# A change to a kernel

A Trainium2 kernel in raw Bass. Each change is traced through the code before it is run; then its result is given, and at the end why.

## The inputs

From the reference program:

~~~python
kernel_name = 'mk_conv_seq_d1_conv_nchw256_124839'
_drawn_inputs = setup_inputs
def setup_inputs(seed: int = 0):
    np.random.seed(seed)
    _w = jnp.asarray
    def _rec_inputs():
        import jax
        import jax.numpy as jnp
        _gk = jax.random.key(seed)
        x = 7.22e-05 + 1 * jax.random.normal(jax.random.fold_in(_gk, 1), (32, 256, 32, 32), jnp.float32)
        return x
    x = _rec_inputs()
    def _L0_conv_setup():
        import jax, jax.numpy as jnp
        import numpy as np
        EPS = 1e-05
        GROUPS = 8
        def group_norm(x, w, b):
            B, C, H, W = x.shape
            xg = x.reshape(B, GROUPS, C // GROUPS, H, W)
            mu = xg.mean(axis=(2, 3, 4), keepdims=True)
            var = xg.var(axis=(2, 3, 4), keepdims=True)
            xn = ((xg - mu) * jax.lax.rsqrt(var + EPS)).reshape(B, C, H, W)
            return xn * w[None, :, None, None] + b[None, :, None, None]
        key = jax.random.key(seed)
        ks = jax.random.split(key, 6)
        B, C, H, W = (32, 256, 32, 32)
        x = jax.random.normal(ks[0], (B, C, H, W), dtype=jnp.float32)
        norm_w = jnp.ones((C,), dtype=jnp.float32)
        norm_b = jnp.zeros((C,), dtype=jnp.float32)
        qkv_w = jax.random.normal(ks[1], (3 * C, C), dtype=jnp.float32) * C ** (-0.5)
        proj_w = jax.random.normal(ks[2], (C, C), dtype=jnp.float32) * C ** (-0.5)
        proj_b = jnp.zeros((C,), dtype=jnp.float32)
        return {'x': x, 'norm_w': norm_w, 'norm_b': norm_b, 'qkv_w': qkv_w, 'proj_w': proj_w, 'proj_b': proj_b}
    _L0_conv_all = _L0_conv_setup()
    _L0_conv_in = {k: v for k, v in _L0_conv_all.items() if k in ('norm_w', 'norm_b', 'qkv_w', 'proj_w', 'proj_b', )}
    del _L0_conv_all
    return {
        "x": x,
        "L0_conv_norm_w": _L0_conv_in["norm_w"],
        "L0_conv_norm_b": _L0_conv_in["norm_b"],
        "L0_conv_qkv_w": _L0_conv_in["qkv_w"],
        "L0_conv_proj_w": _L0_conv_in["proj_w"],
        "L0_conv_proj_b": _L0_conv_in["proj_b"],
    }
def setup_inputs(seed=0):
    import zlib
    import numpy as np
    out = dict(_drawn_inputs(seed))
    spreads = {'L0_conv_norm_w': (1.0, 0.2), 'L0_conv_norm_b': (0.0, 0.1), 'L0_conv_proj_b': (0.0, 0.1)}
    factors = {}
    for name, (base, spread) in spreads.items():
        noise = np.random.default_rng([zlib.crc32(name.encode()), seed]).standard_normal(out[name].shape)
        drawn = base * np.exp(spread * noise) if base else spread * noise
        out[name] = jnp.asarray(drawn.astype(out[name].dtype))
    for name, factor in factors.items():
        out[name] = (out[name] * factor).astype(out[name].dtype)
    return out
~~~

## The kernel

This version passes the check below. Lines that stand in the diff are not repeated here, as marked.

~~~python
from contextlib import ExitStack
import concourse.bass as bass
from concourse import mybir
ALU = mybir.AluOpType
ACT = mybir.ActivationFunctionType
AX_X = mybir.AxisListType.X
F32 = mybir.dt.float32
F32R = mybir.dt.float32r
P = 128
GROUPS = 8
EPS = 1e-5
# ... lines 12 to 18 stand in the diff
    return not isinstance(value, int) or 0 <= value < end
def attention_block(nc, x, norm_w, norm_b, qkv_w, proj_w, proj_b, out):
# ... lines 21 to 26 stand in the diff
    GROUP = C // GROUPS
    OT = 3 * C // P
    LAST = B * STEPS
    assert KB == STEPS and HALVES == 2 and CT == 2 and P % GROUP == 0 and B % 2 == 0
    x_v = x.rearrange("b (t p) n -> b p t n", p=P)
    x_half = x.rearrange("b (t p) (h n) -> b h p t n", p=P, h=HALVES)
    out_half = out.rearrange("b (t p) (h n) -> b h p t n", p=P, h=HALVES)
    with ExitStack() as ctx:
        def sb(name, shape, dt=F32):
            return ctx.enter_context(nc.sbuf_tensor(name, shape, dt))
        def ps(name, shape):
# ... lines 38 to 46 stand in the diff
        valw_lo = sb("valw_lo", [P, CT, C], F32R)
        gain_w = sb("gain_w", [P, CT])
        gain_b = sb("gain_b", [P, CT])
        out_b = sb("out_b", [P, CT])
        ident = sb("ident", [P, P])
        group_mean = sb("group_mean", [P, P])
        minus_half = sb("minus_half", [P, CT])
        x_sb = sb("x_sb", [P, 2, CT, N])
        bn = sb("bn", [P, CT, HALVES, 6])
        chan = sb("chan", [P, CT, 2])
        mu = sb("mu", [P, 2, CT])
        dev = sb("dev", [P, CT])
        dev2 = sb("dev2", [P, CT])
        spread = sb("spread", [P, CT])
        var_eps = sb("var_eps", [P, CT])
        rstd = sb("rstd", [P, CT])
        gain = sb("gain", [P, CT])
        h_hi = sb("h_hi", [P, 2, CT, N], F32R)
        h_lo = sb("h_lo", [P, 2, CT, N], F32R)
        mix_hi = sb("mix_hi", [P, CT, N], F32R)
        mix_lo = sb("mix_lo", [P, CT, N], F32R)
        val_hi = sb("val_hi", [P, KB, C], F32R)
        val_lo = sb("val_lo", [P, KB, C], F32R)
        neg_max = sb("neg_max", [P, 2])
        row_sum = sb("row_sum", [P, 2])
        row_inv = sb("row_inv", [P, 2])
        probs = sb("probs", [P, 2, N])
# ... lines 74 to 81 stand in the diff
        proj_loaded = sem("proj_loaded")
        vectors_loaded = sem("vectors_loaded")
        x_loaded = [sem("x_loaded_even"), sem("x_loaded_odd")]
        again_loaded = [sem("again_loaded_0"), sem("again_loaded_1")]
        stored = [sem("stored_0"), sem("stored_1")]
        zeroed = sem("zeroed")
        ident_ready = sem("ident_ready")
        half_ready = sem("half_ready")
        mean_zeroed = sem("mean_zeroed")
        const_ready = sem("const_ready")
        projT_done = sem("projT_done")
        projT_ready = sem("projT_ready")
        mixw_done = sem("mixw_done")
        valw_done = sem("valw_done")
        fold_hi = sem("fold_hi")
        fold_lo = sem("fold_lo")
        bn_ready = sem("bn_ready")
        chan_ready = sem("chan_ready")
        mean_done = sem("mean_done")
        dev_ready = sem("dev_ready")
        dev2_ready = sem("dev2_ready")
        spread_ready = sem("spread_ready")
        var_done = sem("var_done")
        var_ready = sem("var_ready")
        rstd_ready = sem("rstd_ready")
        gain_ready = sem("gain_ready")
        centred = sem("centred")
        h_hi_ready = sem("h_hi_ready")
        h_ready = sem("h_ready")
        task_done = sem("task_done")
        task_hi = sem("task_hi")
        task_lo = sem("task_lo")
        scores_done = sem("scores_done")
# ... lines 115 to 140 stand in the diff
                first = eng.snap(pair * (2 * STEPS))
                for odd in range(2):
# ... lines 143 to 149 stand in the diff
            def load_x(b, odd):
                sp.dma_start(x_sb[:, odd], x_v[b]).then_inc(x_loaded[odd], DMA_INC)
            load_x(0, 0)
            sp.dma_start(qkv_rows[:], qkv_w.rearrange("(t p) c -> p t c", p=P)).then_inc(qkv_loaded, DMA_INC)
            sp.dma_start(proj_rows[:], proj_w.rearrange("(t p) c -> p t c", p=P)).then_inc(proj_loaded, DMA_INC)
            for tile, vector in ((gain_w, norm_w), (gain_b, norm_b), (out_b, proj_b)):
                sp.dma_start(tile[:], vector.rearrange("(t p) -> p t", p=P),
                             allow_slow_non_contiguous=True).then_inc(vectors_loaded, DMA_INC)
            load_x(1, 1)
            def load_again(b, half):
                if positive(b):
                    sp.wait_ge(stored[half], DMA_INC * b)
                sp.dma_start(y[:, half], x_half[b, half]).then_inc(again_loaded[half], DMA_INC)
# ... lines 163 to 180 stand in the diff
        def _(pool):
            nc.gpsimd.memset(ident[:], 0.0).then_inc(zeroed, 1)
            pool.wait_ge(zeroed, 1)
            nc.gpsimd.affine_select(out=ident[:], in_=ident[:], compare_op=ALU.not_equal, fill=1.0, base=0,
                                    pattern=[[-1, P]], channel_multiplier=1).then_inc(ident_ready, 1)
            def deviation(c):
                pool.wait_ge(var_ready, c + 1)
                if positive(c):
                    pool.wait_ge(gain_ready, c)
# ... lines 190 to 210 stand in the diff
                    act.wait_ge(centred, CT * c + t + 1)
# ... lines 212 to 236 stand in the diff
            nc.vector.memset(group_mean[:], 0.0).then_inc(mean_zeroed, 1)
            dve.wait_ge(mean_zeroed, 1)
            for k in range(P // GROUP):
                members = slice(k * GROUP, (k + 1) * GROUP)
                nc.vector.memset(group_mean[members, members], 1.0 / GROUP).then_inc(const_ready, 1)
            def channel_stats(c, odd, pair, t):
                if t == 0:
                    dve.wait_ge(x_loaded[odd], DMA_INC * (pair + 1))
                for k in range(HALVES):
                    nc.vector.bn_stats(bn[:, t, k], x_sb[:, odd, t, k * BANK:(k + 1) * BANK]).then_inc(bn_ready, 1)
                before = held(dve, c)
                all_stats = held(dve, HALVES * (CT * c + t + 1))
                dve.wait_ge(x_loaded[0], DMA_INC)
                if t == 0 and positive(c):
                    dve.wait_ge(spread_ready, before)
                dve.wait_ge(bn_ready, all_stats)
                nc.vector.bn_aggr(chan[:, t], bn[:, t]).then_inc(chan_ready, 1)
            def group_stats(c, odd, ps_mean):
                dve.wait_ge(mean_done, c + 1)
                nc.vector.tensor_tensor(dev[:], chan[:, :, 0], ps_mean, ALU.subtract).then_inc(dev_ready, 1)
                nc.vector.tensor_copy(mu[:, odd], ps_mean).then_inc(dev_ready, 1)
                dve.wait_ge(dev_ready, 2 * (c + 1))
                nc.vector.tensor_tensor(dev2[:], dev[:], dev[:], ALU.mult).then_inc(dev2_ready, 1)
                dve.wait_ge(dev2_ready, c + 1)
                nc.vector.tensor_tensor(spread[:], dev2[:], chan[:, :, 1], ALU.add).then_inc(spread_ready, 1)
            def group_var(c, ps_var):
                dve.wait_ge(var_done, c + 1)
                if positive(c):
                    dve.wait_ge(rstd_ready, c)
                nc.vector.tensor_scalar(var_eps[:], ps_var, EPS, None, ALU.add).then_inc(var_ready, 1)
            def centre(c, odd):
                dve.wait_ge(vectors_loaded, 3 * DMA_INC)
                dve.wait_ge(rstd_ready, c + 1)
                nc.vector.tensor_tensor(gain[:], rstd[:], gain_w[:], ALU.mult).then_inc(gain_ready, 1)
                dve.wait_ge(gain_ready, c + 1)
                for t in range(CT):
                    nc.vector.tensor_scalar(x_sb[:, odd, t], x_sb[:, odd, t], mu[:, odd, t:t + 1],
                                            gain[:, t:t + 1], ALU.subtract, ALU.mult).then_inc(centred, 1)
            def norm_low(c, odd, t):
                dve.wait_ge(h_hi_ready, CT * c + t + 1)
# ... lines 277 to 304 stand in the diff
                for t in range(CT):
                    nc.vector.scalar_tensor_tensor(y[:, half, t], ps_out[:, t], out_b[:, t:t + 1], y[:, half, t],
# ... lines 307 to 348 stand in the diff
                (w_hi, w_lo), (m_hi, m_lo) = weights, moving
                nc.tensor.matmul(dst, w_hi, m_hi, start=start, stop=False)
                nc.tensor.matmul(dst, w_hi, m_lo, start=False, stop=False)
                return nc.tensor.matmul(dst, w_lo, m_hi, start=False, stop=stop)
            pe.wait_ge(ident_ready, 1)
            pe.wait_ge(proj_loaded, DMA_INC)
# ... lines 355 to 372 stand in the diff
                pe.wait_ge(chan_ready, CT * (c + 1))
                nc.tensor.matmul(dst, group_mean[:], chan[:, :, 0], start=True, stop=True).then_inc(mean_done, 1)
# ... lines 375 to 456 stand in the diff
                        last = split_product(ps_out[:, t], (val_hi[:, m, chans], val_lo[:, m, chans]),
# ... lines 458 to 470 stand in the diff
    import concourse.bacc as _bacc
    from concourse import mybir as _mybir
    from concourse.bass_utils import run_bass_kernel_spmd as _run
    nc = _bacc.Bacc("TRN2", target_bir_lowering=False, num_devices=1)
    arrays, args = {}, []
    shape = inputs["x"].shape
    for name in _INS:
        a = _np.ascontiguousarray(inputs[name])
        if name == "x":
            a = a.reshape(shape[0], shape[1], shape[2] * shape[3])
        arrays[f"in_{name}_dram"] = a
        args.append(nc.dram_tensor(f"in_{name}_dram", a.shape, _mybir.dt.from_np(a.dtype), kind="ExternalInput").ap())
    flat = (shape[0], shape[1], shape[2] * shape[3])
    args.append(nc.dram_tensor("out_dram", flat, _mybir.dt.float32, kind="ExternalOutput").ap())
    attention_block(nc, *args)
    r = _run(nc, [arrays], core_ids=[0])
    return r.results[0]["out_dram"].reshape(shape)
~~~

## The check

Each version is built for the chip and then run in the instruction-level simulator with its race detector on. The run must end, and the outputs must be finite and agree with the reference within bounds. A version can fail by a data race, a semaphore race, a deadlock, NaN or inf, wrong values, a read of memory that it has not written, or a refusal by the build. The simulator fills memory that was never written with NaN and refuses most reads of bytes that still belong to an earlier tile. The race detector takes semaphore waits and drains, with what follows from them, as order. Queue order serves between TensorE's matmuls and transposes, except in the row-tile case below; on another engine it does not order a compute instruction's write after an earlier compute instruction's read, whatever the distance. It also counts as data races, when nothing orders them, two engines on one PSUM bank and 32-partition quadrant, reads included; two matmuls from different row tiles of one tiling mode into one bank and quadrant; and two Pool instructions in which different Q7 cores both read or both write the same 16 partitions, the cores being counted from each operand's start partition. A wait on an engine's compute instruction covers its earlier compute instructions. Most reads of SBUF or PSUM bytes last written under another tensor's name are refused, padding included.

## Change 1, to the kernel above

~~~diff
--- before.py
+++ after.py
@@ -12,7 +12,6 @@
 DMA_INC = 16
 BANK = 512
 STEPS = 8
-PV_LAG = 5
 def positive(count):
     return not isinstance(count, int) or count > 0
 def within(value, end):
@@ -21,6 +20,8 @@
     B, C, N = x.shape
     CT = C // P
     KB = N // P
+    Q = 32
+    QUARTERS = P // Q
     HALVES = N // BANK
     QB = BANK // P
     SCALE = float(C) ** -0.5
@@ -38,9 +39,12 @@
             return ctx.enter_context(nc.psum_tensor(name, shape, F32))
         def sem(name):
             return ctx.enter_context(nc.semaphore(name))
-        qkv_rows = sb("qkv_rows", [P, OT, C])
-        proj_rows = sb("proj_rows", [P, CT, C])
-        projT = sb("projT", [P, CT, C])
+        flipped = sb("flipped", [P, 2, 2, N])
+        moved = sb("moved", [P, 2, 2, QUARTERS, N // QUARTERS])
+        qkv_rows = flipped[:].rearrange("p a b n -> p (a b n)")[:, 0:OT * C].rearrange("p (t c) -> p t c", c=C)
+        first_rows = moved[:].rearrange("p a b s n -> p (a b s n)")[:, 0:2 * CT * C].rearrange("p (t c) -> p t c", c=C)
+        proj_rows = first_rows[:, 0:CT]
+        projT = first_rows[:, CT:2 * CT]
         mixw_hi = sb("mixw_hi", [P, CT, C], F32R)
         mixw_lo = sb("mixw_lo", [P, CT, C], F32R)
         valw_hi = sb("valw_hi", [P, CT, C], F32R)
@@ -74,8 +78,8 @@
         pT_hi = sb("pT_hi", [P, HALVES, KB, BANK], F32R)
         pT_lo = sb("pT_lo", [P, HALVES, KB, BANK], F32R)
         y = sb("y", [P, HALVES, CT, BANK])
-        ps_scores = ps("ps_scores", [P, N])
-        ps_turn = ps("ps_turn", [P, KB, P])
+        ps_scores = ps("ps_scores", [P, 2, N])
+        ps_fold = ps_scores[:, 1].rearrange("p (w t c) -> p w t c", w=2, t=CT)
         ps_task = ps("ps_task", [P, 2, BANK])
         ps_out = ps("ps_out", [P, CT, BANK])
         qkv_loaded = sem("qkv_loaded")
@@ -115,26 +119,40 @@
         max_ready = sem("max_ready")
         exp_done = sem("exp_done")
         inv_ready = sem("inv_ready")
-        probs_ready = sem("probs_ready")
-        turn_done = sem("turn_done")
+        scaled = sem("scaled")
+        flip_ready = sem("flip_ready")
+        pair_moved = [sem(f"pair_moved_{k}") for k in range(STEPS // 2)]
         pT_hi_ready = sem("pT_hi_ready")
         pT_lo_ready = sem("pT_lo_ready")
         pv_done = sem("pv_done")
         y_ready = sem("y_ready")
-        def tasks(g):
-            return g + 3
-        def task_target(i, mix, val):
-            if i < 2 or i >= 6:
-                half = 1 if i < 2 else 0
-                return mix[:, i % 2, half * BANK:(half + 1) * BANK]
-            return val[:, 2 * (i - 2):2 * (i - 2) + 2]
-        def turned(pT, blk):
-            return pT[:, blk // QB, :, (blk % QB) * P:(blk % QB + 1) * P]
+        TASKS = [(0, "last", 3), (1, "mix", (0, 1)), (2, "mix", (1, 1)), (5, "values", 0), (5, "next", (0, 0)),
+                 (6, "values", 1), (6, "next", (1, 0)), (7, "values", 2)]
+        def tasks_of(b, i):
+            exists = {"last": positive(b) and within(b - 1, B), "mix": within(b, B), "values": within(b, B),
+                      "next": within(b + 1, B)}
+            return [(k, kind, arg) for k, (at, kind, arg) in enumerate(TASKS) if at == i and exists[kind]]
+        def task_count(g, i, k):
+            return (g - i) + k + 2
+        def task_target(kind, arg, mix, val):
+            if kind in ("mix", "next"):
+                tile, half = arg
+                return mix[:, tile, half * BANK:(half + 1) * BANK]
+            return val[:, 2 * arg:2 * arg + 2]
+        def turned(pT, i):
+            blk = i % STEPS
+            return pT[:, blk // QB, :, (blk % QB) * P:(blk % QB + 1) * P].rearrange("p j (s r) -> p j s r", r=Q)
+        def arrived(i):
+            blk = i % STEPS
+            return moved[:, blk // 2 % 2, blk % 2].rearrange("p s (j r) -> p j s r", r=Q)
         def held(eng, count):
             if not isinstance(count, int):
                 eng.compute_val(count)
             return count
-        def over_images(eng, image, tail):
+        def over_steps(eng, step):
+            def image(b, odd, g, pair):
+                for i in range(STEPS):
+                    step(b, i, g + i, odd, pair)
             for b in range(2):
                 image(b, b, b * STEPS, 0)
             with eng.Fori(1, B // 2 - 1) as pair:
@@ -143,7 +161,8 @@
                     image(pair * 2 + odd, odd, first + odd * STEPS, pair)
             for b in range(B - 2, B):
                 image(b, b % 2, b * STEPS, b // 2)
-            tail(B, 0, B * STEPS, B // 2)
+            for i in range(STEPS + 1):
+                step(B + i // STEPS, i % STEPS, B * STEPS + i, i // STEPS, (B + i // STEPS) // 2)
         block = ctx.enter_context(nc.Block())
         @block.sync
         def _(sp):
@@ -163,18 +182,30 @@
             def store(b, half):
                 sp.wait_ge(y_ready, CT * (HALVES * b + half + 1))
                 sp.dma_start(out_half[b, half], y[:, half]).then_inc(stored[half], DMA_INC)
-            def image(b, odd, g, pair):
-                if within(b + 2, B):
+            def step(b, i, g, odd, pair):
+                if i == 0 and within(b + 2, B):
                     sp.wait_ge(h_ready, CT * (b + 1))
                     load_x(b + 2, odd)
-                for half in range(HALVES):
-                    if positive(b):
-                        store(b - 1, half)
-                    load_again(b, half)
-            def tail(b, odd, g, pair):
-                for half in range(HALVES):
-                    store(b - 1, half)
-            over_images(sp, image, tail)
+                if i % 2 == 1 and within(g, LAST):
+                    sp.wait_ge(flip_ready, g + 1)
+                    if positive(g - 3):
+                        sp.wait_ge(pT_lo_ready, g - 3)
+                    at = i // 2 % 2
+                    for s in range(QUARTERS):
+                        for d in range(QUARTERS):
+                            sp.dma_start(moved[d * Q:(d + 1) * Q, at, :, s],
+                                         flipped[s * Q:(s + 1) * Q, at, :, d * (N // QUARTERS):(d + 1) * (N // QUARTERS)]
+                                         ).then_inc(pair_moved[i // 2], DMA_INC)
+                if i == 2 and positive(b - 1):
+                    store(b - 2, 1)
+                if i == 2 and positive(b) and within(b - 1, B):
+                    load_again(b - 1, 1)
+                if i == 6 and positive(b):
+                    store(b - 1, 0)
+                if i == 6 and within(b, B):
+                    load_again(b, 0)
+            over_steps(sp, step)
+            store(B - 1, 1)
             for half in range(HALVES):
                 sp.wait_ge(stored[half], DMA_INC * B)
         @block.gpsimd
@@ -190,21 +221,21 @@
                 nc.gpsimd.tensor_tensor(rstd[:], var_eps[:], minus_half[:], ALU.pow).then_inc(rstd_ready, 1)
             pool.wait_ge(half_ready, 1)
             deviation(0)
-            def image(b, odd, g, pair):
-                if within(b + 1, B):
+            def step(b, i, g, odd, pair):
+                if i == 1 and within(b + 1, B):
                     deviation(b + 1)
-            over_images(pool, image, lambda *_: None)
+            over_steps(pool, step)
         @block.scalar
         def _(act):
             act.wait_ge(projT_done, 1)
-            nc.scalar.copy(projT[:], ps_scores[:, 0:CT * C]).then_inc(projT_ready, 1)
+            nc.scalar.copy(projT, ps_scores[:, 0, 0:CT * C]).then_inc(projT_ready, 1)
             act.wait_ge(mixw_done, 1)
-            nc.scalar.mul(mixw_hi[:], ps_turn[:, 0:4], SCALE).then_inc(fold_hi, 1)
+            nc.scalar.mul(mixw_hi[:], ps_fold[:, 0], SCALE).then_inc(fold_hi, 1)
             act.wait_ge(valw_done, 1)
-            nc.scalar.copy(valw_hi[:], ps_turn[:, 4:8]).then_inc(fold_hi, 1)
-            def task_high(b, i, g):
-                act.wait_ge(task_done, tasks(g))
-                nc.scalar.copy(task_target(i, mix_hi, val_hi), ps_task[:, i % 2]).then_inc(task_hi, 1)
+            nc.scalar.copy(valw_hi[:], ps_fold[:, 1]).then_inc(fold_hi, 1)
+            def task_high(g, i, k, kind, arg):
+                act.wait_ge(task_done, task_count(g, i, k))
+                nc.scalar.copy(task_target(kind, arg, mix_hi, val_hi), ps_task[:, k % 2]).then_inc(task_hi, 1)
             def norm_high(c, odd):
                 act.wait_ge(vectors_loaded, 3 * DMA_INC)
                 for t in range(CT):
@@ -212,25 +243,25 @@
                     nc.scalar.activation(h_hi[:, odd, t], x_sb[:, odd, t], ACT.Identity,
                                          bias=gain_b[:, t:t + 1]).then_inc(h_hi_ready, 1)
             norm_high(0, 0)
-            task_high(-1, 6, -2)
-            task_high(-1, 7, -1)
-            def step(b, i, g, odd):
-                if within(g - 1, LAST):
-                    act.wait_ge(turn_done, g)
-                    blk = (i - 1) % STEPS
-                    nc.scalar.copy(turned(pT_hi, blk), ps_turn[:]).then_inc(pT_hi_ready, 1)
+            for tile in range(CT):
+                task_high(0, 0, tile - 1, "next", (tile, 0))
+            def step(b, i, g, odd, pair):
+                s = i % 2
+                if within(g - 4, LAST):
+                    pairs = (g - 4 - (i - 4) % STEPS) * (QUARTERS * QUARTERS * DMA_INC // STEPS)
+                    act.wait_ge(pair_moved[(i - 4) % STEPS // 2], pairs + QUARTERS * QUARTERS * DMA_INC)
+                    nc.scalar.copy(turned(pT_hi, i - 4), arrived(i - 4)).then_inc(pT_hi_ready, 1)
                 if within(g, LAST):
                     act.wait_ge(max_ready, g + 1)
-                    nc.scalar.activation(probs[:, i % 2], ps_scores[:], ACT.Exp, bias=neg_max[:, i % 2:i % 2 + 1],
-                                         accum_out=row_sum[:, i % 2:i % 2 + 1]).then_inc(exp_done, 1)
-                if within(g + 2, LAST):
-                    task_high(b, i, g)
+                    nc.scalar.activation(probs[:, s], ps_scores[:, s], ACT.Exp, bias=neg_max[:, s:s + 1],
+                                         accum_out=row_sum[:, s:s + 1]).then_inc(exp_done, 1)
+                    act.wait_ge(inv_ready, g + 1)
+                    nc.scalar.mul(probs[:, s], probs[:, s], row_inv[:, s:s + 1]).then_inc(scaled, 1)
+                for k, kind, arg in tasks_of(b, i):
+                    task_high(g, i, k, kind, arg)
                 if i == 2 and within(b + 1, B):
                     norm_high(b + 1, 1 - odd)
-            def image(b, odd, g, pair):
-                for i in range(STEPS):
-                    step(b, i, g + i, odd)
-            over_images(act, image, lambda b, odd, g, pair: step(b, 0, g, odd))
+            over_steps(act, step)
         @block.vector
         def _(dve):
             nc.vector.memset(minus_half[:], -0.5).then_inc(half_ready, 1)
@@ -277,28 +308,28 @@
                 nc.vector.scalar_tensor_tensor(h_lo[:, odd, t], x_sb[:, odd, t], gain_b[:, t:t + 1],
                                                h_hi[:, odd, t].bitcast(F32), ALU.add,
                                                ALU.subtract).then_inc(h_ready, 1)
-            def task_low(b, i, g):
-                dve.wait_ge(task_hi, tasks(g))
-                nc.vector.tensor_tensor(task_target(i, mix_lo, val_lo), ps_task[:, i % 2],
-                                        task_target(i, mix_hi, val_hi).bitcast(F32), ALU.subtract).then_inc(task_lo, 1)
+            def task_low(g, i, k, kind, arg):
+                dve.wait_ge(task_hi, task_count(g, i, k))
+                nc.vector.tensor_tensor(task_target(kind, arg, mix_lo, val_lo), ps_task[:, k % 2],
+                                        task_target(kind, arg, mix_hi, val_hi).bitcast(F32),
+                                        ALU.subtract).then_inc(task_lo, 1)
             for t in range(CT):
                 channel_stats(0, 0, 0, t)
             group_stats(0, 0, ps_out[:, 0, 0:CT])
             group_var(0, ps_out[:, 1, 0:CT])
             dve.wait_ge(fold_hi, 1)
-            nc.vector.scalar_tensor_tensor(mixw_lo[:], ps_turn[:, 0:4], SCALE, mixw_hi[:].bitcast(F32),
+            nc.vector.scalar_tensor_tensor(mixw_lo[:], ps_fold[:, 0], SCALE, mixw_hi[:].bitcast(F32),
                                            ALU.mult, ALU.subtract).then_inc(fold_lo, 1)
             dve.wait_ge(fold_hi, 2)
-            nc.vector.tensor_tensor(valw_lo[:], ps_turn[:, 4:8], valw_hi[:].bitcast(F32),
+            nc.vector.tensor_tensor(valw_lo[:], ps_fold[:, 1], valw_hi[:].bitcast(F32),
                                     ALU.subtract).then_inc(fold_lo, 1)
             centre(0, 0)
             for t in range(CT):
                 norm_low(0, 0, t)
             for t in range(CT):
                 channel_stats(1, 1, 0, t)
-            task_low(-1, 6, -2)
-            task_low(-1, 7, -1)
-            group_stats(1, 1, ps_task[:, 0, 0:CT])
+            for tile in range(CT):
+                task_low(0, 0, tile - 1, "next", (tile, 0))
             def residual(b, half):
                 dve.wait_ge(pv_done, HALVES * b + half + 1)
                 dve.wait_ge(again_loaded[half], DMA_INC * (b + 1))
@@ -307,42 +338,38 @@
                                                    ALU.add, ALU.add).then_inc(y_ready, 1)
             def step(b, i, g, odd, pair):
                 s = i % 2
+                if i == 0 and positive(b - 1):
+                    residual(b - 2, 1)
+                if i == 4 and positive(b) and within(b - 1, B):
+                    residual(b - 1, 0)
                 if within(g, LAST):
                     dve.wait_ge(scores_done, g + 1)
-                    nc.vector.tensor_reduce(neg_max[:, s:s + 1], ps_scores[:], AX_X, ALU.max,
+                    nc.vector.tensor_reduce(neg_max[:, s:s + 1], ps_scores[:, s], AX_X, ALU.max,
                                             negate=True).then_inc(max_ready, 1)
-                if within(g - 1, LAST):
-                    blk = (i - 1) % STEPS
-                    dve.wait_ge(pT_hi_ready, g)
-                    nc.vector.tensor_tensor(turned(pT_lo, blk), ps_turn[:], turned(pT_hi, blk).bitcast(F32),
+                if within(g - 4, LAST):
+                    dve.wait_ge(pT_hi_ready, g - 3)
+                    nc.vector.tensor_tensor(turned(pT_lo, i - 4), arrived(i - 4), turned(pT_hi, i - 4).bitcast(F32),
                                             ALU.subtract).then_inc(pT_lo_ready, 1)
                 if within(g, LAST):
                     dve.wait_ge(exp_done, g + 1)
                     nc.vector.reciprocal(row_inv[:, s:s + 1], row_sum[:, s:s + 1]).then_inc(inv_ready, 1)
-                    dve.wait_ge(inv_ready, g + 1)
-                    nc.vector.tensor_scalar(probs[:, s], probs[:, s], row_inv[:, s:s + 1], None,
-                                            ALU.mult).then_inc(probs_ready, 1)
-                if within(g + 2, LAST):
-                    task_low(b, i, g)
+                if i == 2 and within(b + 1, B):
+                    centre(b + 1, 1 - odd)
+                if i == 3 and within(b + 1, B):
+                    for t in range(CT):
+                        norm_low(b + 1, 1 - odd, t)
+                if i in (5, 7) and within(b + 2, B):
+                    channel_stats(b + 2, odd, pair + 1, (i - 5) // 2)
+                if within(g, LAST):
+                    dve.wait_ge(scaled, g + 1)
+                    nc.vector.transpose(flipped[:, i // 2 % 2, s], probs[:, s]).then_inc(flip_ready, 1)
+                for k, kind, arg in tasks_of(b, i):
+                    task_low(g, i, k, kind, arg)
                 if i == 0 and within(b + 1, B):
-                    group_var(b + 1, ps_task[:, 1, 0:CT])
-                if i in (0, 4) and positive(b):
-                    residual(b - 1, i // 4)
+                    group_stats(b + 1, 1 - odd, ps_task[:, 1, 0:CT])
                 if i == 1 and within(b + 1, B):
-                    centre(b + 1, 1 - odd)
-                if i in (2, 3) and within(b + 1, B):
-                    norm_low(b + 1, 1 - odd, i - 2)
-                if i in (5, 6) and within(b + 2, B):
-                    channel_stats(b + 2, odd, pair + 1, i - 5)
-                if i == 7 and within(b + 2, B):
-                    group_stats(b + 2, odd, ps_task[:, 0, 0:CT])
-            def image(b, odd, g, pair):
-                for i in range(STEPS):
-                    step(b, i, g + i, odd, pair)
-            def tail(b, odd, g, pair):
-                for i in range(PV_LAG):
-                    step(b, i, g + i, odd, pair)
-            over_images(dve, image, tail)
+                    group_var(b + 1, ps_task[:, 0, 0:CT])
+            over_steps(dve, step)
         @block.tensor
         def _(pe):
             def split_product(dst, weights, moving, start, stop):
@@ -355,18 +382,18 @@
             for k in range(CT):
                 for t in range(CT):
                     at = k * C + t * P
-                    last = nc.tensor.transpose(ps_scores[:, at:at + P], proj_rows[:, t, k * P:(k + 1) * P], ident[:])
+                    last = nc.tensor.transpose(ps_scores[:, 0, at:at + P], proj_rows[:, t, k * P:(k + 1) * P], ident[:])
             last.then_inc(projT_done, 1)
             pe.wait_ge(qkv_loaded, DMA_INC)
             for c in range(CT):
                 for t in range(CT):
-                    last = nc.tensor.matmul(ps_turn[:, 2 * c:2 * c + 2], qkv_rows[:, t, c * P:(c + 1) * P],
+                    last = nc.tensor.matmul(ps_fold[:, 0, c], qkv_rows[:, t, c * P:(c + 1) * P],
                                             qkv_rows[:, CT + t], start=(t == 0), stop=(t == CT - 1))
             last.then_inc(mixw_done, 1)
             pe.wait_ge(projT_ready, 1)
             for c in range(CT):
                 for t in range(CT):
-                    last = nc.tensor.matmul(ps_turn[:, 4 + 2 * c:6 + 2 * c], qkv_rows[:, 2 * CT + t, c * P:(c + 1) * P],
+                    last = nc.tensor.matmul(ps_fold[:, 1, c], qkv_rows[:, 2 * CT + t, c * P:(c + 1) * P],
                                             projT[:, t], start=(t == 0), stop=(t == CT - 1))
             last.then_inc(valw_done, 1)
             def mean_over_groups(c, dst):
@@ -375,82 +402,41 @@
             def var_over_groups(c, dst):
                 pe.wait_ge(spread_ready, c + 1)
                 nc.tensor.matmul(dst, group_mean[:], spread[:], start=True, stop=True).then_inc(var_done, 1)
-            def task(b, i, g, odd):
-                bank = ps_task[:, i % 2]
-                if i < 2 or i >= 6:
-                    half = 1 if i < 2 else 0
+            def task(k, kind, arg, odd):
+                bank = ps_task[:, k % 2]
+                if kind in ("mix", "next"):
+                    tile, half = arg
+                    chans = slice(tile * P, (tile + 1) * P)
                     cols = slice(half * BANK, (half + 1) * BANK)
                     for k in range(CT):
-                        chans = slice((i % 2) * P, (i % 2 + 1) * P)
                         last = split_product(bank, (mixw_hi[:, k, chans], mixw_lo[:, k, chans]),
                                              (h_hi[:, odd, k, cols], h_lo[:, odd, k, cols]), k == 0, k == CT - 1)
                 else:
                     for m in range(2):
-                        keys = slice((2 * (i - 2) + m) * P, (2 * (i - 2) + m + 1) * P)
+                        keys = slice((2 * arg + m) * P, (2 * arg + m + 1) * P)
                         for k in range(CT):
                             last = split_product(bank[:, m * C:(m + 1) * C],
                                                  (h_hi[:, odd, k, keys], h_lo[:, odd, k, keys]),
                                                  (valw_hi[:, k], valw_lo[:, k]), k == 0, k == CT - 1)
                 last.then_inc(task_done, 1)
+            def keys_by_quarter(h, odd, k, half):
+                return h[:, odd, k].rearrange("p (j d a) -> p d j a", d=QUARTERS, a=Q)[:, 2 * half:2 * half + 2]
             pe.wait_ge(const_ready, P // GROUP)
             mean_over_groups(0, ps_out[:, 0, 0:CT])
             var_over_groups(0, ps_out[:, 1, 0:CT])
             pe.wait_ge(fold_lo, 2)
             pe.wait_ge(h_ready, CT)
-            task(-1, 6, -2, 0)
-            task(-1, 7, -1, 0)
-            pe.wait_ge(task_lo, 1)
-            mean_over_groups(1, ps_task[:, 0, 0:CT])
-            def step(b, i, g, odd):
-                if within(g, LAST):
-                    if i == 0:
-                        pe.wait_ge(task_lo, tasks(g - 1))
-                    if i == 4:
-                        pe.wait_ge(task_lo, tasks(g - 3))
-                    if positive(g):
-                        pe.wait_ge(exp_done, g)
-                    q = slice(i * P, (i + 1) * P)
-                    for half in range(HALVES):
-                        cols = slice(half * BANK, (half + 1) * BANK)
-                        for k in range(CT):
-                            last = split_product(ps_scores[:, cols], (mix_hi[:, k, q], mix_lo[:, k, q]),
-                                                 (h_hi[:, odd, k, cols], h_lo[:, odd, k, cols]), k == 0, k == CT - 1)
-                    last.then_inc(scores_done, 1)
-                if within(g - 1, LAST):
-                    pe.wait_ge(probs_ready, g)
-                    if positive(g - 1):
-                        pe.wait_ge(pT_lo_ready, g - 1)
-                    for m in range(KB):
-                        last = nc.tensor.transpose(ps_turn[:, m], probs[:, (i - 1) % 2, m * P:(m + 1) * P], ident[:])
-                    last.then_inc(turn_done, 1)
-                if i == 0 and within(b + 1, B):
-                    pe.wait_ge(task_lo, tasks(g - 1))
-                    var_over_groups(b + 1, ps_task[:, 1, 0:CT])
-                if i == 7 and within(b + 2, B):
-                    pe.wait_ge(task_lo, tasks(g - 1))
-                    mean_over_groups(b + 2, ps_task[:, 0, 0:CT])
-                if within(g + 2, LAST):
-                    pe.wait_ge(task_lo, tasks(g - 2))
-                    if i == 0 and within(b + 1, B):
-                        pe.wait_ge(dev_ready, 2 * (b + 2))
-                    if i == 1 and within(b + 1, B):
-                        pe.wait_ge(var_ready, b + 2)
-                    if i == 6:
-                        pe.wait_ge(h_ready, CT * (b + 2))
-                    task(b, i, g, 1 - odd if i >= 6 else odd)
-                products(b, i, g)
+            for tile in range(CT):
+                task(tile - 1, "next", (tile, 0), 0)
             def products(b, i, g):
-                if not within(g - PV_LAG, LAST):
-                    return
-                quarter = (i - PV_LAG) % QB
-                half = 1 if PV_LAG - QB <= i < PV_LAG else 0
+                half, quarter = i // QB, i % QB
                 if quarter == 0:
-                    pe.wait_ge(pT_lo_ready, g - 1)
-                    done = CT * (HALVES * b + (half if half == 0 else -1))
-                    if positive(done):
-                        pe.wait_ge(y_ready, done)
+                    pe.wait_ge(pT_lo_ready, g - 4)
+                    if positive(HALVES * (b - 1) + half):
+                        pe.wait_ge(y_ready, CT * (HALVES * (b - 1) + half))
                 if half == 0:
-                    pe.wait_ge(task_lo, tasks(g - 3))
+                    k = [k for k, (_, kind, arg) in enumerate(TASKS) if kind in ("values", "last") and arg == quarter][0]
+                    pe.wait_ge(task_lo, task_count(g, i, k) - (0 if k == 0 else STEPS))
                 for m in range(2 * quarter, 2 * quarter + 2):
                     for t in range(CT):
                         chans = slice(t * P, (t + 1) * P)
@@ -458,13 +444,41 @@
                                              (pT_hi[:, half, m], pT_lo[:, half, m]), m == 0, m == KB - 1)
                 if quarter == QB - 1:
                     last.then_inc(pv_done, 1)
-            def image(b, odd, g, pair):
-                for i in range(STEPS):
-                    step(b, i, g + i, odd)
-            def tail(b, odd, g, pair):
-                for i in range(PV_LAG):
-                    step(b, i, g + i, odd)
-            over_images(pe, image, tail)
+            def step(b, i, g, odd, pair):
+                s = i % 2
+                if within(g, LAST):
+                    if i == 0:
+                        pe.wait_ge(task_lo, g if positive(g) else CT)
+                    if i == 4:
+                        pe.wait_ge(task_lo, task_count(g, i, 2))
+                    if positive(g - 1):
+                        pe.wait_ge(exp_done, g - 1)
+                    q = slice(i * P, (i + 1) * P)
+                    for half in range(HALVES):
+                        for k in range(CT):
+                            last = split_product(ps_scores[:, s, half * BANK:(half + 1) * BANK],
+                                                 (mix_hi[:, k, q], mix_lo[:, k, q]),
+                                                 (keys_by_quarter(h_hi, odd, k, half),
+                                                  keys_by_quarter(h_lo, odd, k, half)), k == 0, k == CT - 1)
+                    last.then_inc(scores_done, 1)
+                for k, kind, arg in tasks_of(b, i):
+                    pe.wait_ge(task_lo, task_count(g, i, k) - 2)
+                    if k == 1 and within(b + 1, B):
+                        pe.wait_ge(dev_ready, 2 * (b + 2))
+                    if k == 2 and within(b + 1, B):
+                        pe.wait_ge(var_ready, b + 2)
+                    if kind == "next":
+                        pe.wait_ge(h_ready, CT * (b + 2))
+                    task(k, kind, arg, odd if kind in ("mix", "values") else 1 - odd)
+                if i == 0 and within(b + 1, B):
+                    pe.wait_ge(task_lo, task_count(g, i, -1))
+                    mean_over_groups(b + 1, ps_task[:, 1, 0:CT])
+                if i == 1 and within(b + 1, B):
+                    pe.wait_ge(task_lo, task_count(g, i, 0))
+                    var_over_groups(b + 1, ps_task[:, 0, 0:CT])
+                if within(g - STEPS, LAST):
+                    products(b, i, g)
+            over_steps(pe, step)
 _INS = ["x", "L0_conv_norm_w", "L0_conv_norm_b", "L0_conv_qkv_w", "L0_conv_proj_w", "L0_conv_proj_b"]
 def kernel(**inputs):
     import numpy as _np
~~~

### Trace

1. The diff, in order.
- Constants: `PV_LAG` is removed; `Q = 32` and `QUARTERS = 4` are added.
- SBUF: `flipped` and `moved` are new, and `qkv_rows`, `proj_rows` and `projT` become views of them.
- PSUM: `ps_scores` becomes `[P, 2, N]`, `ps_turn` goes, and `ps_fold` views the second half of `ps_scores`.
- Semaphores: `scaled`, `flip_ready` and four `pair_moved` replace `probs_ready` and `turn_done`.
- `TASKS`, `tasks_of` and `task_count` replace `tasks(g)`; `over_steps` replaces `over_images`.
- SP: 16 DMAs per pair of blocks; stores and reloads of `y` move.
- Pool: `deviation` moves to step 1.
- ACT: the copy into `pT_hi` lags by 4 and reads `moved`; ACT now scales `probs`.
- DVE: a transpose into `flipped`; residuals and statistics move.
- PE: the probability transposes go, keys are read in a permuted order, and products lag by 8.

2. Space. PSUM: `ps_scores` takes 4 banks, `ps_task` 2 and `ps_out` 2, which makes 8 of 8. SBUF in KiB: fold weights 8, `x_sb` 16, `h` 32, `mix` 16, `val` 16, `probs` 8, `pT` 64, `y` 8, constants 1, `flipped` and `moved` 32. The sum is 201 plus small vectors, against about 208 usable on the Trainium skill's SBUF page. It fits.

3. Aliases. Does a flip overwrite `qkv_rows` while PE reads it? DVE waits `fold_hi` 2, which follows `valw_done`, and PE's earlier instructions are covered by that. The DMAs into `moved` follow `flip_ready`, so `proj_rows` and `projT` are finished as well. The views belong to the same tensors, so no foreign name is read. Closed.

4. Permutation. Score column `d*256 + j*32 + a` holds key `j*128 + d*32 + a`. The 32×32 transpose places query `s*32+r` at column `d*256 + j*32 + r` of partition `s*32+a`. The DMA moves it to partition `d*32+a`, entry `[s, j*32+r]`. `arrived` reads `p j s r`, and `turned` stores block `j`, query `s*32+r`. The values match. Each operand has three free dims, and partitions are crossed only through dim 0, one DMA per quarter.

5. `moved` and `flipped` reuse. Each pair adds 16·16 = 256 to its semaphore per image. For g=4 the ACT wait is 0·32+256 = 256; for g=12 it is 8·32+256 = 512. At g=5 SP waits `pT_lo_ready` 2, so blocks 0 and 1 have been consumed before slot 0 is rewritten. DVE at g=4 waits `pT_hi_ready` 1 before it flips into slot 0; ACT had waited for all 256 of that pair. The next increments on each `pair_moved` come after its previous consumption. Closed.

6. `ps_scores` and `probs`. At g=2 PE waits `exp_done` 1, so slot 0 is free. ACT's exp at g=2 waits `max_ready` 3, which DVE raises after the flip of block 0, so `probs` slot 0 is free. Scaling waits `inv_ready`, which follows `exp_done`. Closed.

7. `pT` reuse. Which wait keeps ACT from overwriting a half that PE still reads? The writer is `nc.scalar.copy(turned(pT_hi, i - 4), arrived(i - 4))`, first in the ACT step. Half 0 of image b is written at steps 4 to 7 of image b. PE reads it in `products` at steps 0 to 3 of image b+1, one `quarter` per step, two key blocks `m` each.

Take image 1. At g=8..11 PE reads half 0 of image 0, m=0..7. At g=12 ACT writes half 0, block column 0, for image 1: `pT_hi[:, 0, 0:8, 0:128]`, all eight key blocks.
- PE at g=11 issues the scores with `scores_done` 12 and only afterwards `products`, quarter 3, reading `pT_hi[:, 0, 6]` and `[:, 0, 7]` over 512 columns, then `pv_done`.
- ACT at g=12 waits only `pair_moved[0]` ≥ 512 before the copy. Those DMAs were issued at g=9, after the flips of blocks 8 and 9.
- ACT's latest wait reaching PE is at g=11: `max_ready` 12, from a reduction that waited `scores_done` 12. That covers quarters 0 to 2 but not the later quarter 3.
- `inv_ready` 12 follows `exp_done` 12 and brings nothing later from PE. Steps 3 and 4 hold no entry of `TASKS`, and `centred` at step 2 is earlier.

8. Can another route carry `pv_done` to ACT? The wait is in DVE's `residual`, run first at DVE step 4. ACT's copy precedes ACT's `max_ready` wait of that step, and needs no DVE instruction of step 4. SP's DMA wait on `pT_lo_ready` is also older. The removed code had ACT wait `turn_done`, a PE increment; that wait went with `ps_turn`. So the write of `pT_hi[:, 0, 6:8, 0:128]` and PE's read of it are unordered. Half 1 repeats this: PE's quarter 3 at step 7, ACT's copy at step 0 of the next image. DVE's `pT_lo` write comes after `residual`, so at step 4 it is covered.

9. Task counts. Startup gives counts 1 and 2; image 0 skips k=0 and uses 3..9; image 1 starts at 8+0+2 = 10. These agree. For b=31, `exists["next"]` is false, so k=4 and k=6 are skipped. Image 30 ends at 240+7+2 = 249, and k=0..3 of image 31 give 250..253. The k=5 task raises `task_done` to 254, while ACT waits `task_count` = 248+5+2 = 255. PE's k=7 task waits `task_lo` ≥ 257−2 = 255, with only 253 reached. Neither can move: the end of the run hangs at g=254 and 255.

10. Bank handoffs for statistics. `mean_over_groups` uses bank 1 after `task_lo` g+1, and k=1 waits `dev_ready`; `var_over_groups` uses bank 0 after k=0, and k=2 waits `var_ready`. These close.

11. Weighing. Two faults stand. The hang in image 31 is certain, but it lies at g=254. The unordered `pT_hi` overwrite is present from g=12, in image 1, and in the images after it, whatever the timing, because no chain of waits covers it. The race detector should therefore meet the data race first, long before the task counters stall.

Verdict before the run: it fails with a data race (chance of passing: 2 in 100).

### Result

The version failed with a data race.

~~~text
RaceCondition: Single-core race (core 0)
WRITE(pT_hi) without proper synchronization with prior op READ(pT_hi) which is PE instruction #300, but this WRITE is only synchronized with PE instructions through #294.
Prior Instruction I-2381 :  PE Matmult out=[dt.float32@ps_out_set+512:[[1024, 128], [1, 512]]] in=[dt.float32r@pT_hi_set+3072:[[8192, 128], [1, 512]], dt.float32r@val_lo_set+1664:[[2048, 128], [1, 128]]] start_tensor_calc=False stop_tensor_calc=False tile_size=(128, 128) tile_position=(0, 0) 
Current Instruction I-802 : ACT TensorCopy wait:S[pair_moved_0]>=512 out=[dt.float32r@pT_hi_set:[[8192, 128], [512, 8], [1, 128]]] in=[dt.float32@moved_set:[[4096, 128], [32, 8], [256, 4], [1, 32]]]  update:S[pT_hi_ready]++1
~~~

## Trying a fix

Steps 7 and 8 found it: I-802 is ACT's g=12 copy, behind `pair_moved_0` >= 512; I-2381, PE #300, reads `pT_hi`+3072, key block 6, beyond covered #294. ACT needs `pv_done` at both half starts. Step 9's count slip needs mending too.

~~~diff
--- before.py
+++ after.py
@@ -134,5 +134,8 @@
             return [(k, kind, arg) for k, (at, kind, arg) in enumerate(TASKS) if at == i and exists[kind]]
         def task_count(g, i, k):
-            return (g - i) + k + 2
+            at = (g - i) + k
+            skipped = [n for n, entry in enumerate(TASKS)
+                       if entry[1] == "next" and isinstance(at, int) and at >= LAST - STEPS + n]
+            return at + 2 - len(skipped)
         def task_target(kind, arg, mix, val):
             if kind in ("mix", "next"):
@@ -251,4 +254,6 @@
                     pairs = (g - 4 - (i - 4) % STEPS) * (QUARTERS * QUARTERS * DMA_INC // STEPS)
                     act.wait_ge(pair_moved[(i - 4) % STEPS // 2], pairs + QUARTERS * QUARTERS * DMA_INC)
+                    if i % QB == 0 and positive(HALVES * (b - 1) + i // QB):
+                        act.wait_ge(pv_done, HALVES * (b - 1) + i // QB)
                     nc.scalar.copy(turned(pT_hi, i - 4), arrived(i - 4)).then_inc(pT_hi_ready, 1)
                 if within(g, LAST):
@@ -437,5 +442,5 @@
                 if half == 0:
                     k = [k for k, (_, kind, arg) in enumerate(TASKS) if kind in ("values", "last") and arg == quarter][0]
-                    pe.wait_ge(task_lo, task_count(g, i, k) - (0 if k == 0 else STEPS))
+                    pe.wait_ge(task_lo, task_count(g if k == 0 else g - STEPS, i, k))
                 for m in range(2 * quarter, 2 * quarter + 2):
                     for t in range(CT):
@@ -463,5 +468,5 @@
                     last.then_inc(scores_done, 1)
                 for k, kind, arg in tasks_of(b, i):
-                    pe.wait_ge(task_lo, task_count(g, i, k) - 2)
+                    pe.wait_ge(task_lo, task_count(g, i, k - 2))
                     if k == 1 and within(b + 1, B):
                         pe.wait_ge(dev_ready, 2 * (b + 2))
~~~

ACT waits `pv_done` 1 at g=12 and 2 at g=16. PE raises them at g=11 and g=15, needing nothing later from ACT, so no cycle arises. Image 31's tasks k=5 and k=7 now count 254 and 255, the last task 256; PE's bank waits there become 253, 254 and 254. SBUF and PSUM are unchanged. The remaining risk is a fault in the steady images or tail that the early race hid. Chance of passing: 85 in 100.

The patched version passed the check.

The run confirms that the patched version passes the simulator's check and ends without the hang; it was not run on a chip. The patch cures both faults. Its `pv_done` wait gives up the overlap of ACT's copy with quarter 3, as the reuse requires. Only for the last task, k=0 at step 256, is 254 more than bank 0 needs, since k=2 ended at 252. No run tested the count edits alone.

## Why change 1 failed

A wait for newly moved data does not by itself order a write after an old read of the bytes that the write replaces; here the moves into `moved` are not ordered after PE's quarter 3. By the Trainium skill's architecture page, engines run in parallel and are ordered by semaphores alone, so a chip could mix image 1's probabilities into image 0's product (not run). Before the change, ACT's `turn_done` wait followed PE's products of the earlier steps. For the counters, each target has to count only tasks that exist; the old tasks ran one per step, without gaps.

The trace in hindsight. The verdict before the run was right. Step 7 decided it: it named ACT's copy at g=12, the `pair_moved[0]` value 512 and PE's uncovered read in quarter 3. Step 8 closed the other routes from `pv_done` to ACT. Its half 1 repeat was never reported by a run, but its count agrees with the code.

The second fault, step 9, also recounts: after image 30 `task_done` is 249, and k=5 of image 31 raises it to 254 while ACT waits 255. That hang was never run by itself. The patched version subtracts the skipped entries, so ACT waits 254. The bank waits had to change as well: k=5 has to wait for k=3 at 253, where 254−2 would give only 252. In step 4, "one DMA per quarter" is wrong: the code issues one for each source and destination quarter, 16 per pair of blocks, as step 1 says. The mapping there is right.

To carry over. When a change takes away a buffer whose semaphore also ordered a reused operand (here `turn_done` held ACT behind PE's earlier products), find a wait that reaches the last reader of each reused half, since the wait for the new data's arrival covers old reads only where the move itself is ordered after them.
